# A change to a kernel

A Trainium2 kernel in raw Bass. Each change is traced through the code before it is run; then its result is given, and at the end why.

## The inputs

From the reference program:

~~~python
kernel_name = 'mk_lm_tower_d2_tok_ids256_r4_82a087'
~~~

The reference program's inputs, by name, type and shape:

~~~text
x: int32 [16, 128]
L0_tok_W: float32 [50257, 64]
L0_attn_Wq: float32 [64, 64]
L0_attn_Wk: float32 [64, 64]
L0_attn_Wv: float32 [64, 64]
L0_ffn_gamma: float32 [64]
L0_ffn_beta: float32 [64]
L0_ffn_Wr: float32 [64, 8]
L0_ffn_br: float32 [8]
L0_ffn_W1: float32 [8, 64, 128]
L0_ffn_b1: float32 [8, 128]
L0_ffn_W2: float32 [8, 128, 64]
L0_ffn_b2: float32 [8, 64]
L1_attn_Wq: float32 [64, 64]
L1_attn_bq: float32 [64]
L1_attn_Wk: float32 [64, 64]
L1_attn_bk: float32 [64]
L1_attn_Wv: float32 [64, 64]
L1_attn_bv: float32 [64]
L1_attn_Wg: float32 [64, 192]
L1_attn_bg: float32 [192]
L1_attn_input_bias: float32 [64]
L1_attn_norm_scale: float32 [64]
L1_ffn_route_id: int32 [64]
L1_ffn_Wi: float32 [128, 64]
L1_ffn_bi: float32 [128]
L1_ffn_Wr: float32 [2, 16, 128, 128]
L1_ffn_br: float32 [2, 16, 128]
L1_ffn_Ws: float32 [2, 1, 128, 128]
L1_ffn_bs: float32 [2, 1, 128]
L1_ffn_Wo: float32 [64, 128]
L1_ffn_bo: float32 [64]
~~~

## The kernel

This version passes the check below. Parts that the changes do not touch are left out, as marked.

~~~python
from contextlib import ExitStack
import numpy as np
import concourse.bass as bass
from concourse import mybir
P = 128
B = 16
D = 64
HALVES = 2
Q = 4
BQ = B // Q
PQ = BQ // HALVES
C = BQ * D
E = 8
HID = 128
NE1 = 16
L1 = 2
GROUPS = 64
GT = B * P // GROUPS
GQ = GROUPS // Q
PARTS = 3
LEVELS = 7
EPS = 1e-5
SCALE = D ** -0.5
MASKED = 1e10
ALU = mybir.AluOpType
ACT = mybir.ActivationFunctionType
# ... lines 27 to 29 left out
AX = mybir.AxisListType
C_ID = 0
C_CAUSAL = C_ID + P
C_SUM = C_CAUSAL + P
C_MASK = C_SUM + LEVELS * P
C_TIE = C_MASK + (LEVELS + 1) * P
C_RANK = C_TIE + E * E
C_POS = C_RANK + E
C_HALF = C_POS + D
C_POW = C_HALF + HALVES
C_ROW = C_POW + BQ
N_CONST = C_ROW + 1
(M_V0, M_F, M_I, M_Q, M_K, M_V, M_O) = range(7)
NM = 7
(K_GAMMA, K_BETA, K_BGI, K_IB, K_BGF, K_BQ, K_BK) = range(7)
NK = 7
R_BR = 0
R_NS = R_BR + E
R_BO = R_NS + D
R_BV = R_BO + D
R_BG = R_BV + D
NR = R_BG + D
W_W2 = 0
W_WO = W_W2 + E * D
W_B1 = W_WO + D
W_BI = W_B1 + E
NW = W_BI + 1
# ... lines 57 to 91 left out
def tower(nc, table, tokens, route, consts_d, pick_d, wqk_d, diag_d, wr_d, first_d, cols_d, rows_d, hid_d, b2_d,
          routed_d, shared_d, bias_d, shared_bias_d, out):
    with ExitStack() as ctx:
        def sb(name, shape, dt=F32):
            return ctx.enter_context(nc.sbuf_tensor(name, shape, dt))
        def sem(name):
            return ctx.enter_context(nc.semaphore(name))
        psum = ctx.enter_context(nc.psum_tensor("psum", [P, 8, 512], F32))
        turned_w = psum[:, 1, :].bitcast(BF16)
        consts = sb("consts", [P, N_CONST])
# ... lines 102 to 127 left out
        mv = sb("mv", [P, 4, B, 2])
# ... lines 129 to 132 left out
        xT = norm[:, 1, :]
# ... lines 134 to 142 left out
        logit = sb("logit", [P, 2, BQ, E])
        ge = work[:, 3, 0:2 * BQ * E * E].rearrange("p (a b e j) -> p a b e j", a=2, b=BQ, e=E)
        sel = sb("sel", [P, 2, BQ, E])
        back = sb("back", [P, 2, BQ, E])
# ... lines 147 to 158 left out
        sp = work[:, 3, :]
# ... lines 160 to 169 left out
        G = work[:, 0:4, :].rearrange("p (a n) (m c) -> p a (n m) c", a=2, c=C)
# ... lines 171 to 180 left out
        outs = kT
        tok_in = sem("tok_in")
        consts_in = sem("consts_in")
        small_in = sem("small_in")
        diag_in = sem("diag_in")
        first_in = sem("first_in")
        hid_in = sem("hid_in")
        route_in = sem("route_in")
        slots_in = sem("slots_in")
        embed_in = [sem(f"embed_in{q}") for q in range(Q)]
        out_done = sem("out_done")
        zeroed = sem("zeroed")
        score_w_ps = sem("score_w_ps")
        score_w_ok = sem("score_w_ok")
        setup_ok = sem("setup_ok")
        ln_stats = sem("ln_stats")
        ln_rstd = sem("ln_rstd")
        ln_out = sem("ln_out")
        xT_ps = sem("xT_ps")
        xT_ok = sem("xT_ok")
        z_ps = sem("z_ps")
        z_ok = sem("z_ok")
        pick_in = sem("pick_in")
# ... lines 204 to 262 left out
        a_order = sem("a_order")
        def qs(q):
            return slice(q * C, (q + 1) * C)
        def per_seq(ap, n=BQ, k=D):
            return ap.unsqueeze(2).to_broadcast([P, n, k])
        def repeated(ap, n, k):
            return ap.unsqueeze(1).to_broadcast([P, n, k])
        block = ctx.enter_context(nc.Block())
        @block.sync
        def _(sp):
            sp.dma_start(tok_sb[:, :], tokens).then_inc(tok_in, 16)
            sp.dma_start(wqk[:, :, :], wqk_d).then_inc(small_in, 16)
            sp.dma_start(consts[:, :], consts_d).then_inc(consts_in, 16)
            sp.dma_start(rows[:, :], rows_d.partition_broadcast(P)).then_inc(small_in, 16)
            sp.wait_ge(zeroed, 4)
            for n in range(HALVES):
                part = slice(n * D, (n + 1) * D)
                sp.dma_start(diag[part, :, part], diag_d).then_inc(diag_in, 16)
                sp.dma_start(router_w[part, n * E:(n + 1) * E], wr_d).then_inc(diag_in, 16)
                sp.dma_start(cols[part, :], cols_d).then_inc(diag_in, 16)
                sp.dma_start(first[part, :, :], first_d).then_inc(first_in, 16)
            sp.dma_start(hidw[:, :], hid_d).then_inc(hid_in, 16)
            sp.dma_start(pick[:, :, :].rearrange("p e m -> p (e m)"), pick_d).then_inc(pick_in, 16)
            for n in range(BQ):
                sp.dma_start(b2[n * E:(n + 1) * E, n * D:(n + 1) * D], b2_d).then_inc(pick_in, 16)
            sp.dma_start(route_sb[:, :], route.partition_broadcast(P)).then_inc(route_in, 16)
            sp.dma_start(shared[:, :], shared_d).then_inc(slots_in, 16)
            sp.dma_start(routed[:, :], routed_d).then_inc(slots_in, 16)
            for n in range(PARTS):
                sp.dma_start(bias_rows[32 * n:32 * n + NE1, :], bias_d).then_inc(bias_in, 16)
            sp.dma_start(bias_sh[:, :], shared_bias_d.partition_broadcast(P)).then_inc(bias_in, 16)
            for q in range(Q):
                sp.wait_ge(out_ok, q + 1)
                sp.dma_start(out[q * BQ:(q + 1) * BQ].rearrange("b t d -> t b d"),
                             outs[:, qs(q)].rearrange("p (b d) -> p b d", b=BQ)).then_inc(out_done, 16)
            sp.wait_ge(out_done, 16 * Q)
        @block.gpsimd
        def _(gp):
            def power(n, q, scale, shift, src, wait, done):
                seqs = slice(q * BQ, (q + 1) * BQ)
                gp.wait_ge(*wait)
                nc.gpsimd.tensor_scalar(var[:, n, seqs], src, scale, shift, ALU.mult, ALU.add).then_inc(g_order, 1)
                count[0] += 1
                gp.wait_ge(g_order, count[0])
                nc.gpsimd.tensor_tensor(rstd[:, n, seqs], var[:, n, seqs], consts[:, C_POW:C_POW + BQ],
                                        ALU.pow).then_inc(done, 1)
            count = [0]
            def norm_power(n, q):
                scale, shift = (1.0 + EPS, EPS * EPS) if n == 1 else (1.0, EPS)
                power(n, q, scale, shift, mv[:, n, q * BQ:(q + 1) * BQ, 1], (ln_stats, n * Q + q + 1), ln_rstd)
            gp.wait_ge(tok_in, 16)
            gp.wait_ge(consts_in, 16)
            for q in range(Q):
                for b in range(q * BQ, (q + 1) * BQ):
                    nc.gpsimd.indirect_dma_start(
                        out=h[:, b * D:(b + 1) * D], out_offset=None, in_=table,
                        in_offset=bass.IndirectOffsetOnAxis(ap=tok_sb[:, b:b + 1], axis=0),
                    ).then_inc(embed_in[q], 16)
                if q >= 1:
                    norm_power(0, q - 1)
            norm_power(0, Q - 1)
            for q in range(Q):
                norm_power(1, q)
            gp.wait_ge(slots_in, 32)
            gp.wait_ge(route_in, 16)
            for n in range(L1):
                nc.gpsimd.tensor_tensor(shared[:, n * HID:(n + 1) * HID], shared[:, n * HID:(n + 1) * HID],
                                        ident, ALU.add).then_inc(g_order, 1)
            count[0] += L1
            gp.wait_ge(g_order, count[0])
            W = L1 * HID
            def merge(q):
                slots = (slots_a, slots_b)[q // 2]
                if q >= 2:
                    gp.wait_ge(u_ps, 4 * (q + 1))
                with gp.Fori(0, GQ) as g:
                    expert = gp.value_load(route_sb[0:1, bass.ds(g + q * GQ, 1)], min_val=0, max_val=NE1 - 1)
                    nc.gpsimd.tensor_tensor(slots[:, bass.ds(g * W + q % 2 * GQ * W, W)],
                                            routed[:, bass.ds(expert * W, W)], shared[:, :],
                                            ALU.add).then_inc(slot_ok, 1)
            merge(0)
            merge(1)
            for q in range(Q):
                norm_power(2, q)
            def mask_levels(q):
                gp.wait_ge(score_ok, q + 1)
                if q >= 2:
                    gp.wait_ge(u_ps, 4 * (q - 1))
                for n in range(3, LEVELS + 1):
                    mask = consts[:, C_MASK + n * P:C_MASK + (n + 1) * P]
                    last = nc.gpsimd.tensor_tensor(
                        level_s[:, q % 2, n, :].rearrange("p (b t) -> p b t", b=BQ),
                        score[:, q % 2, :].rearrange("p (b t) -> p b t", b=BQ),
                        repeated(mask, BQ, P), ALU.mult)
                last.then_inc(level_s_ok, 1)
            def rms_power(q):
                power(4, q, 1.0 / D, 1e-8, var[:, 3, q * BQ:(q + 1) * BQ], (ms_ok, q + 1), rms_ok)
            mask_levels(0)
            for i in range(Q):
                if i + 1 < Q:
                    mask_levels(i + 1)
# ... lines 364 to 372 left out
        @block.scalar
        def _(act):
            def copy_xT(n, q):
                act.wait_ge(xT_ps, n * Q + q + 1)
                src = psum[:, q % 2, 0:C]
                if n == 3:
                    copy_apart(src, q, lambda o, i, part: nc.scalar.activation(o, i, ACT.Copy), xT_ok)
                elif n == 1:
                    def affine(o, i, part):
                        return nc.scalar.activation(o, i, ACT.Identity, bias=cols[part, K_BETA:K_BETA + 1],
                                                    scale=cols[part, K_GAMMA:K_GAMMA + 1])
                    affine(xT[:, qs(q)], src, slice(0, P))
                    copy_apart(src, q, affine, xT_ok)
                else:
                    nc.scalar.activation(xT[:, qs(q)], src, ACT.Copy).then_inc(xT_ok, 1)
            def copy_apart(src, q, copy, done):
                for n in range(HALVES):
                    part = slice(n * D, (n + 1) * D)
                    last = copy(apart[part, q, n, :], src[part], part)
                last.then_inc(done, 1)
            def copy_z(q):
                act.wait_ge(z_ps, q + 1)
                copy_apart(psum[:, 2, 0:C], q, lambda o, i, part: nc.scalar.activation(o, i, ACT.Copy), z_ok)
            def softmax_exp(q):
                act.wait_ge(s_bias, q + 1)
                if q >= 2:
                    act.wait_ge(av_ps, q - 1)
                for j in range(BQ):
                    k = q * BQ + j
                    last = nc.scalar.activation(prob[:, q % 2, j, :], sc[:, q % 2, j, :], ACT.Exp,
                                                bias=nbias[:, k:k + 1], scale=SCALE,
                                                accum_out=psums[:, k:k + 1])
                last.then_inc(prob_ok, 1)
            act.wait_ge(diag_in, 16 * 6)
            act.wait_ge(zeroed, 5)
            for i in range(Q + 2):
                if i < Q:
                    copy_xT(0, i)
                if 0 <= i - 1 < Q:
                    copy_z(i - 1)
                if 0 <= i - 2 < Q:
                    softmax_exp(i - 2)
            copy_xT(1, 0)
            def router_tanh(q):
                act.wait_ge(logit_off, q + 1)
                nc.scalar.activation(off[:, q % 2, :, :], off[:, q % 2, :, :], ACT.Tanh).then_inc(tanh_ok, 1)
            def copy_wT(q):
                act.wait_ge(wT_ps, q + 1)
                if q >= 2:
                    act.wait_ge(spread_ps, E * (q - 1))
                    act.wait_ge(y_ps, q - 1)
                nc.scalar.activation(wT_b[0:PARTS * E, q % 2, :], turned_w[0:PARTS * E, 0:512], ACT.Copy)
                nc.scalar.activation(wT_f[0:BQ * E, q % 2, :], psum[0:BQ * E, 1, C:C + P], ACT.Copy).then_inc(wT_ok, 1)
            def gelu(k):
                act.wait_ge(up_ps, k + 1)
                if k >= 4:
                    act.wait_ge(down_ps, k - 3)
                nc.scalar.activation(hid[:, k % 4, :], psum[:, 3 + k % 2, :], ACT.Gelu,
                                     bias=hidw[:, W_B1 + k % E:W_B1 + k % E + 1]).then_inc(up_ok, 1)
            def copy_yT(q):
                act.wait_ge(down_ps, E * (q + 1))
                if q >= 2:
                    act.wait_ge(y_ps, q - 1)
                nc.scalar.activation(yT[:, q % 2, :], psum[:, 7, 0:C], ACT.Copy).then_inc(yT_ok, 1)
            act.wait_ge(hid_in, 16)
            act.wait_ge(zeroed, 6)
            router_tanh(0)
            copy_wT(0)
            for k in range(Q * E):
                q, e = k // E, k % E
                gelu(k)
                if e == 0 and q + 1 < Q:
                    copy_xT(1, q + 1)
                if e == 2 and q >= 1:
                    copy_yT(q - 1)
                if e == 4 and q + 1 < Q:
                    router_tanh(q + 1)
                if e == 7 and q + 1 < Q:
                    copy_wT(q + 1)
            copy_yT(Q - 1)
            act.wait_ge(setup_ok, 1)
            def gates(q):
                act.wait_ge(gates_ps, q + 1)
                nc.scalar.activation(li[:, qs(q)], psum[:, 2 + q % 2 * 3, 0:C], ACT.Tanh, bias=cols2[:, 0:1],
                                     scale=0.1)
                nc.scalar.activation(sp[:, qs(q)], psum[:, 2 + q % 2 * 3, C:2 * C], ACT.Relu,
                                     bias=cols[:, K_BGF:K_BGF + 1])
                nc.scalar.activation(fs[:, qs(q)], psum[:, 2 + q % 2 * 3, C:2 * C], ACT.Abs,
                                     bias=cols[:, K_BGF:K_BGF + 1])
                nc.scalar.activation(kT[:, qs(q)], psum[:, 3 + q % 2 * 3, 0:C], ACT.Identity, bias=cols2[:, 2:3],
                                     scale=SCALE).then_inc(gates_read, 1)
            def copy_score(q):
                act.wait_ge(score_ps, q + 1)
# ... lines 466 to 490 left out
            def decays(q):
                act.wait_ge(expo_ok, q + 1)
                nc.scalar.activation(fs[:, qs(q)], phi[:, qs(q)], ACT.Exp)
                nc.scalar.activation(li[:, qs(q)], li[:, qs(q)], ACT.Exp).then_inc(decay_ok, 1)
# ... lines 495 to 545 left out
        @block.tensor
        def _(pe):
            def transpose_x(n, q):
                k = n * Q + q
                pe.wait_ge(ln_out, k + 1)
                if k >= 2:
                    pe.wait_ge(xT_ok, k - 1)
                for b in range(PQ):
                    last = nc.tensor.transpose(psum[:, q % 2, b * P:(b + 1) * P],
                                               xn[:, q * C + b * P:q * C + (b + 1) * P], ident)
                last.then_inc(xT_ps, 1)
            pe.wait_ge(consts_in, 16)
            pe.wait_ge(small_in, 32)
            for n in range(HALVES):
                last = nc.tensor.matmul(psum[n * D:(n + 1) * D, 7, 0:D], wqk[:, 0, :], wqk[:, 1, :],
                                        start=True, stop=True)
            last.then_inc(score_w_ps, 1)
            def project(q):
                pe.wait_ge(xT_ok, q + 1)
                if q >= 1:
                    pe.wait_ge(z_ok, q)
                nc.tensor.matmul(psum[:, 2, 0:C], score_w[:, :], xT[:, qs(q)], start=True, stop=True).then_inc(z_ps, 1)
            def scores(q):
                pe.wait_ge(z_ok, q + 1)
                if q >= 2:
                    pe.wait_ge(s_masked, q - 1)
                for b in range(PQ):
                    last = nc.tensor.matmul(psum[:, 5 + q % 2, b * 2 * P:(b + 1) * 2 * P],
                                            xT[:, q * C + b * P:q * C + (b + 1) * P],
                                            apart[:, q, :, b * P:(b + 1) * P], start=True, stop=True)
                last.then_inc(s_ps, 1)
                if q >= 2:
                    pe.wait_ge(vs_ok, q - 1)
                for b in range(PQ):
                    last = nc.tensor.matmul(psum[:, 3 + q % 2, b * P:(b + 1) * P],
                                            xT[:, q * C + b * P:q * C + (b + 1) * P], diag[:, M_V0, :],
                                            start=True, stop=True)
                last.then_inc(v_ps, 1)
            def attend(q):
                pe.wait_ge(prob_ok, q + 1)
                pe.wait_ge(vs_ok, q + 1)
                if q >= 1:
                    pe.wait_ge(av_added, q)
                for b in range(PQ):
                    for n in range(HALVES):
                        at = slice(b * P + n * D, b * P + (n + 1) * D)
                        last = nc.tensor.matmul(psum[:, 7, at], prob[:, q % 2, b * HALVES + n, :],
                                                vs[:, q % 2, at], start=True, stop=True)
                last.then_inc(av_ps, 1)
            pe.wait_ge(score_w_ok, 2)
            pe.wait_ge(diag_in, 16 * 6)
            for i in range(Q + 3):
                if i < Q:
                    transpose_x(0, i)
                if 0 <= i - 1 < Q:
                    project(i - 1)
                if 0 <= i - 2 < Q:
                    scores(i - 2)
                if 0 <= i - 3 < Q:
                    attend(i - 3)
            def router(q):
                pe.wait_ge(xT_ok, Q + q + 1)
                if q == 0:
                    pe.wait_ge(xT_ok, Q)
                else:
                    pe.wait_ge(wT_ok, q)
                for b in range(PQ):
                    last = nc.tensor.matmul(psum[:, 1, b * HALVES * E:(b + 1) * HALVES * E],
                                            xT[:, q * C + b * P:q * C + (b + 1) * P], router_w[:, :],
                                            start=True, stop=True)
                last.then_inc(logit_ps, 1)
            def turn_weights(q):
                pe.wait_ge(weights_ok, q + 1)
                for b in range(PQ):
                    for n in range(HALVES):
                        at = (n * PQ + b) * P
                        nc.tensor.transpose(turned_w[0:PARTS * E, at:at + P],
                                            wsplit[:, q % 2, b * HALVES + n, :, :].rearrange("p a e -> p (a e)"),
                                            ident_b)
                nc.tensor.transpose(psum[0:BQ * E, 1, C:C + P],
                                    wfull[:, q % 2, :, :].rearrange("p b e -> p (b e)"), ident).then_inc(wT_ps, 1)
            def up(k):
                if k == 0:
                    pe.wait_ge(first_in, 32)
                    pe.wait_ge(vs_ok, Q)
                if k >= 2:
                    pe.wait_ge(up_ok, k - 1)
                nc.tensor.matmul(psum[:, 3 + k % 2, :], first[:, k % E, :],
                                 apart[:, k // E, :, :].rearrange("p h c -> p (h c)"),
                                 start=True, stop=True).then_inc(up_ps, 1)
            def spread(k):
                if k == 0:
                    pe.wait_ge(s_masked, Q)
                if k % E == 0:
                    pe.wait_ge(wT_ok, k // E + 1)
                if k >= 2:
                    pe.wait_ge(weigh_ok, k - 1)
                nc.tensor.matmul(psum[:, 5 + k % 2, :], pick[:, k % E, :], wT_b[:, k // E % 2, :],
                                 start=True, stop=True).then_inc(spread_ps, 1)
            def down(k):
                pe.wait_ge(weigh_ok, k + 1)
                if k == 0:
                    pe.wait_ge(av_added, Q)
                    pe.wait_ge(hid_in, 16)
                elif k % E == 0:
                    pe.wait_ge(yT_ok, k // E)
                e = k % E
                for n in range(HALVES):
                    last = nc.tensor.matmul(psum[n * D:(n + 1) * D, 7, 0:C],
                                            hidw[:, W_W2 + e * D:W_W2 + (e + 1) * D],
                                            hid[:, k % 4, n * C:(n + 1) * C], start=e == 0, stop=e == E - 1)
                last.then_inc(down_ps, 1)
            def experts_out(q):
                pe.wait_ge(yT_ok, q + 1)
                if q >= 1:
                    pe.wait_ge(y_added, q)
                nc.tensor.matmul(psum[:, 2, 0:C], wT_f[:, q % 2, :], b2[:, :], start=True, stop=False,
                                 skip_group_check=True)
                for b in range(PQ):
                    last = nc.tensor.matmul(psum[:, 2, b * P:(b + 1) * P], yT[:, q % 2, b * P:(b + 1) * P], ident,
                                            start=False, stop=b == PQ - 1, skip_group_check=True)
                last.then_inc(y_ps, 1)
            pe.wait_ge(pick_in, 16 * (1 + BQ))
            transpose_x(1, 0)
            router(0)
            turn_weights(0)
            pe.wait_ge(z_ok, Q)
            for k in range(Q * E + 2):
                q, e = k // E, k % E
                if k < Q * E:
                    up(k)
                    spread(k)
                if k >= 2:
                    down(k - 2)
# ... lines 680 to 682 left out
                    router(q + 1)
                if e == 3 and q >= 1:
                    experts_out(q - 1)
                if e == 6 and q + 1 < Q:
                    turn_weights(q + 1)
            experts_out(Q - 1)
            def gates(q):
                pe.wait_ge(xT_ok, 2 * Q + q + 1)
                if q == 0:
                    pe.wait_ge(y_added, Q)
                    pe.wait_ge(up_ok, Q * E)
                    pe.wait_ge(weigh_ok, Q * E)
                    pe.wait_ge(yT_ok, Q)
                if q >= 2:
                    pe.wait_ge(gates_read, q - 1)
                for k, (bank, at) in zip((M_I, M_F, M_K), ((2, 0), (2, C), (3, 0))):
                    nc.tensor.matmul(psum[:, bank + q % 2 * 3, at:at + C], diag[:, k, :], xT[:, qs(q)],
                                     start=True, stop=True)
                if q >= 1:
                    pe.wait_ge(q_ok, q)
                last = nc.tensor.matmul(psum[:, 4, 0:C], diag[:, M_Q, :], xT[:, qs(q)], start=True, stop=True)
                last.then_inc(gates_ps, 1)
                if q >= 1:
                    pe.wait_ge(vo_ok, q)
                for b in range(PQ):
                    last = nc.tensor.matmul(psum[:, 7, b * 2 * P:(b + 1) * 2 * P],
                                            xT[:, q * C + b * P:q * C + (b + 1) * P],
                                            diag[:, M_V:M_O + 1, :].rearrange("p m c -> p (m c)"),
                                            start=True, stop=True)
                last.then_inc(vo_ps, 1)
            def score(q):
                pe.wait_ge(gates_read, q + 1)
                pe.wait_ge(q_ok, q + 1)
                if q < 2:
                    pe.wait_ge(gates_read, Q)
                else:
                    pe.wait_ge(score_ok, q - 1)
                for b in range(PQ):
                    last = nc.tensor.matmul(psum[:, 5 + q % 2, b * 2 * P:(b + 1) * 2 * P],
                                            kT[:, q * C + b * P:q * C + (b + 1) * P],
                                            apart[:, q, :, b * P:(b + 1) * P], start=True, stop=True)
                last.then_inc(score_ps, 1)
# ... lines 725 to 756 left out
            def arguments(q, n):
                k = 4 * q + n
                if q == 0 and n == 0:
                    pe.wait_ge(decay_t, Q)
                    pe.wait_ge(xT_ok, 3 * Q)
                if k >= 2:
                    pe.wait_ge(G_ok, k - 1)
                for j in range(min(2, LEVELS - 2 * n)):
                    at = C_SUM + (2 * n + j) * P
                    last = nc.tensor.matmul(psum[:, k % 2, j * C:(j + 1) * C], consts[:, at:at + P],
                                            phi_t[:, q, :], start=True, stop=True)
                last.then_inc(arg_ps, 1)
# ... lines 769 to 793 left out
                if i < 2:
                    score(i + 2)
            def feed_first(q):
                pe.wait_ge(xT_ok, 3 * Q + q + 1)
                if q == 0:
                    pe.wait_ge(u_read, 4 * Q)
                else:
                    pe.wait_ge(f0_ok, q)
                nc.tensor.matmul(psum[:, 2, :], first[:, E, :], apart[:, q, :, :].rearrange("p h c -> p (h c)"),
                                 start=True, stop=True).then_inc(f0_ps, 1)
# ... lines 804 to 866 left out
        def _(dve):
            count = [0]
            def link(ins):
                count[0] += 1
                ins.then_inc(v_order, 1)
                dve.wait_ge(v_order, count[0])
# ... lines 873 to 895 left out
            def feed_biases():
                dve.wait_ge(route_in, 16)
                link(nc.vector.tensor_copy(route_f[:, :], route_sb[:, :]))
                nc.vector.tensor_scalar(one_hot[:, :].rearrange("p (g t) -> p g t", g=GROUPS),
                                        per_seq(route_f[:, :], GROUPS, GT), consts[:, C_ROW:C_ROW + 1], None,
                                        ALU.is_equal).then_inc(hot_ok, 1)
                dve.wait_ge(bias_in, 16 * (PARTS + 1))
                link(nc.vector.tensor_tensor(bias_rows[:, :], bias_rows[:, :], bias_sh[:, :], ALU.add))
                for n, spans in enumerate((((0, P),), ((32, 64), (64, P)), ((64, P),))):
                    for lo, hi in spans:
                        if n > 0:
                            link(nc.vector.tensor_tensor(bias_rows[lo:hi, :], bias_rows[lo:hi, :],
                                                         bias_b[lo:hi, :], ALU.subtract))
                        link(nc.vector.tensor_copy(bias_b[lo:hi, :], bias_rows[lo:hi, :]))
                nc.vector.memset(route_f[:, 0:1], 0.0).then_inc(hot_ok, 1)
            def stats(n, q):
                for b in range(q * BQ, (q + 1) * BQ):
                    last = nc.vector.bn_stats(bn[:, b, :], h[:, b * D:(b + 1) * D])
                link(last)
                for b in range(q * BQ, (q + 1) * BQ):
                    last = nc.vector.bn_aggr(mv[:, n, b, :], bn[:, b, :])
                last.then_inc(ln_stats, 1)
            def normalise(n, q):
                dve.wait_ge(ln_rstd, n * Q + q + 1)
                for b in range(q * BQ, (q + 1) * BQ):
                    last = nc.vector.tensor_scalar(xn[:, b * D:(b + 1) * D], h[:, b * D:(b + 1) * D],
                                                   mv[:, n, b, 0:1], rstd[:, n, b:b + 1], ALU.subtract, ALU.mult)
                last.then_inc(ln_out, 1)
            def embed(q):
                dve.wait_ge(embed_in[q], 16 * BQ)
                link(nc.vector.tensor_tensor(h[:, qs(q)].rearrange("p (b d) -> p b d", b=BQ),
                                             h[:, qs(q)].rearrange("p (b d) -> p b d", b=BQ),
                                             repeated(consts[:, C_POS:C_POS + D], BQ, D), ALU.add))
                stats(0, q)
            def softmax_bias(q):
                dve.wait_ge(s_ps, q + 1)
                if q >= 2:
                    dve.wait_ge(prob_ok, q - 1)
                nc.vector.tensor_tensor(sc[:, q % 2, :, :],
                                        psum[:, 5 + q % 2, :].rearrange("p (b t) -> p b t", b=BQ),
                                        repeated(consts[:, C_CAUSAL:C_CAUSAL + P], BQ, P),
                                        ALU.subtract).then_inc(s_masked, 1)
                dve.wait_ge(s_masked, q + 1)
                seqs = slice(q * BQ, (q + 1) * BQ)
                link(nc.vector.tensor_reduce(nmax[:, seqs], sc[:, q % 2, :, :], AX.X, ALU.max, negate=True))
                nc.vector.tensor_scalar(nbias[:, seqs], nmax[:, seqs], SCALE, None, ALU.mult).then_inc(s_bias, 1)
            def scale_v(q):
                seqs = slice(q * BQ, (q + 1) * BQ)
                dve.wait_ge(prob_ok, q + 1)
                link(nc.vector.reciprocal(rsum[:, seqs], psums[:, seqs]))
                dve.wait_ge(v_ps, q + 1)
                if q >= 2:
                    dve.wait_ge(av_ps, q - 1)
                nc.vector.tensor_tensor(vs[:, q % 2, :].rearrange("p (b d) -> p b d", b=BQ),
                                        psum[:, 3 + q % 2, 0:C].rearrange("p (b d) -> p b d", b=BQ),
                                        per_seq(rsum[:, seqs]), ALU.mult).then_inc(vs_ok, 1)
            def add_attention(q):
                dve.wait_ge(av_ps, q + 1)
                nc.vector.tensor_tensor(h[:, qs(q)], psum[:, 7, 0:C], h[:, qs(q)], ALU.add).then_inc(av_added, 1)
                dve.wait_ge(av_added, q + 1)
                stats(1, q)
            dve.wait_ge(consts_in, 16)
            for i in range(Q + 4):
                if i < Q:
                    embed(i)
                if 0 <= i - 1 < Q:
                    normalise(0, i - 1)
                if 0 <= i - 3 < Q:
                    softmax_bias(i - 3)
                if 0 <= i - 4 < Q:
                    scale_v(i - 4)
                    add_attention(i - 4)
                if 0 <= i - 5 < Q:
                    normalise(1, i - 5)
            normalise(1, Q - 1)
            def choose(q):
                a = q % 2
                lg, cmp, se, bk = logit[:, a], ge[:, a], sel[:, a], back[:, a]
                dve.wait_ge(logit_ps, q + 1)
                link(nc.vector.tensor_tensor(lg, psum[:, 1, 0:BQ * E].rearrange("p (b e) -> p b e", b=BQ),
                                             repeated(rows[:, R_BR:R_BR + E], BQ, E), ALU.add))
                link(nc.vector.tensor_tensor(cmp, lg.unsqueeze(2).to_broadcast([P, BQ, E, E]),
                                             lg.unsqueeze(3).to_broadcast([P, BQ, E, E]), ALU.is_ge))
                flat = cmp.rearrange("p b e j -> p b (e j)")
                link(nc.vector.tensor_tensor(flat, flat, repeated(consts[:, C_TIE:C_TIE + E * E], BQ, E * E),
                                             ALU.mult))
                nc.vector.tensor_reduce(se, cmp, AX.X, ALU.add)
                link(nc.vector.tensor_reduce(bk, cmp.rearrange("p b e j -> p b j e"), AX.X, ALU.add))
                link(nc.vector.tensor_tensor(se, se, bk, ALU.subtract))
                link(nc.vector.tensor_tensor(se, se, repeated(consts[:, C_RANK:C_RANK + E], BQ, E), ALU.is_lt))
                link(nc.vector.tensor_tensor(bk, se, lg, ALU.mult))
                link(nc.vector.tensor_reduce(lsum[:, a, :], bk, AX.X, ALU.add))
                link(nc.vector.tensor_scalar(lsum[:, a, :], lsum[:, a, :], 0.5, None, ALU.mult))
                nc.vector.tensor_tensor(off[:, a], lg, per_seq(lsum[:, a, :], BQ, E), ALU.subtract).then_inc(logit_off, 1)
            def weights(q):
                a = q % 2
                dve.wait_ge(tanh_ok, q + 1)
                if q >= 2:
                    dve.wait_ge(wT_ps, q - 1)
                link(nc.vector.tensor_scalar(off[:, a], off[:, a], 0.5, 0.5, ALU.mult, ALU.add))
                link(nc.vector.tensor_tensor(wfull[:, a], off[:, a], sel[:, a], ALU.mult))
                link(nc.vector.tensor_copy(wsplit[:, a, :, 0, :], wfull[:, a]))
                link(nc.vector.tensor_tensor(wrest[:, a], wfull[:, a], wsplit[:, a, :, 0, :], ALU.subtract))
                link(nc.vector.tensor_copy(wsplit[:, a, :, 1, :], wrest[:, a]))
                link(nc.vector.tensor_tensor(wrest[:, a], wrest[:, a], wsplit[:, a, :, 1, :], ALU.subtract))
                nc.vector.tensor_copy(wsplit[:, a, :, 2, :], wrest[:, a]).then_inc(weights_ok, 1)
            def weigh(k):
                dve.wait_ge(up_ok, k + 1)
                dve.wait_ge(spread_ps, k + 1)
                nc.vector.tensor_tensor(hid[:, k % 4, :], psum[:, 5 + k % 2, :], hid[:, k % 4, :],
                                        ALU.mult).then_inc(weigh_ok, 1)
            def add_experts(q):
                dve.wait_ge(y_ps, q + 1)
                nc.vector.tensor_tensor(h[:, qs(q)], psum[:, 2, 0:C], h[:, qs(q)], ALU.add).then_inc(y_added, 1)
                dve.wait_ge(y_added, q + 1)
                stats(2, q)
            choose(0)
            weights(0)
            for k in range(Q * E):
                q, e = k // E, k % E
                weigh(k)
                if e == 2 and q + 1 < Q:
                    choose(q + 1)
                if e == 4 and q + 1 < Q:
                    weights(q + 1)
                if e == 3 and q >= 1:
                    add_experts(q - 1)
                if e == 5 and q >= 1:
                    normalise(2, q - 1)
            feed_biases()
            add_experts(Q - 1)
# ... lines 1027 to 1041 left out
                def two(tile):
                    return tile[:, qs(q)].rearrange("p (b t) -> p b t", b=PQ)
# ... lines 1044 to 1118 left out
            def add_recurrence(q):
                seqs = slice(q * BQ, (q + 1) * BQ)
                g3 = gated[:, q % 2, :].rearrange("p (b d) -> p b d", b=BQ)
                dve.wait_ge(rms_ok, q + 1)
                link(nc.vector.tensor_tensor(g3, g3, per_seq(rstd[:, 4, seqs]), ALU.mult))
                link(nc.vector.tensor_tensor(g3, g3, repeated(rows[:, R_NS:R_NS + D], BQ, D), ALU.mult))
                link(nc.vector.tensor_tensor(h[:, qs(q)], h[:, qs(q)], gated[:, q % 2, :], ALU.add))
                stats(3, q)
# ... lines 1127 to 1138 left out
            add_recurrence(Q - 1)
            normalise(3, Q - 2)
            normalise(3, Q - 1)
            dve.wait_ge(ln_out, 4 * Q)
            for q in range(Q):
                last = nc.vector.tensor_tensor(h[:, qs(q)].rearrange("p (b d) -> p b d", b=BQ),
                                               h[:, qs(q)].rearrange("p (b d) -> p b d", b=BQ),
# ... lines 1146 to 1161 left out
def kernel(**inputs):
# ... lines 1163 to 1191 left out
    for name, x in arrays.items():
        x = np.ascontiguousarray(x)
        feeds[f"in_{name}"] = x
        args.append(nc.dram_tensor(f"in_{name}", x.shape, mybir.dt.from_np(x.dtype), kind="ExternalInput").ap())
    out = nc.dram_tensor("out_0", (B, P, D), F32, kind="ExternalOutput").ap()
# ... lines 1197 to 1200 left out
~~~

## The check

Each version is built for the chip and then run in the instruction-level simulator with its race detector on. The run must end, and the outputs must be finite and agree with the reference within bounds. A version can fail by a data race, a semaphore race, a deadlock, NaN or inf, wrong values, a read of memory that it has not written, or a refusal by the build. The simulator fills memory that was never written with NaN and refuses most reads of bytes that still belong to an earlier tile.

## Change 1, to the kernel above

~~~diff
--- before.py
+++ after.py
@@ -30,15 +30,15 @@
 AX = mybir.AxisListType
 C_ID = 0
 C_CAUSAL = C_ID + P
-C_SUM = C_CAUSAL + P
-C_MASK = C_SUM + LEVELS * P
-C_TIE = C_MASK + (LEVELS + 1) * P
+C_TIE = C_CAUSAL + P
 C_RANK = C_TIE + E * E
 C_POS = C_RANK + E
 C_HALF = C_POS + D
 C_POW = C_HALF + HALVES
 C_ROW = C_POW + BQ
-N_CONST = C_ROW + 1
+C_SUM = C_ROW + 1
+C_MASK = C_SUM + LEVELS * P
+N_CONST = C_MASK + (LEVELS + 1) * P
 (M_V0, M_F, M_I, M_Q, M_K, M_V, M_O) = range(7)
 NM = 7
 (K_GAMMA, K_BETA, K_BGI, K_IB, K_BGF, K_BQ, K_BK) = range(7)
@@ -181,6 +181,7 @@
         outs = kT
         tok_in = sem("tok_in")
         consts_in = sem("consts_in")
+        levels_in = sem("levels_in")
         small_in = sem("small_in")
         diag_in = sem("diag_in")
         first_in = sem("first_in")
@@ -272,7 +273,7 @@
         def _(sp):
             sp.dma_start(tok_sb[:, :], tokens).then_inc(tok_in, 16)
             sp.dma_start(wqk[:, :, :], wqk_d).then_inc(small_in, 16)
-            sp.dma_start(consts[:, :], consts_d).then_inc(consts_in, 16)
+            sp.dma_start(consts[:, 0:C_SUM], consts_d[:, 0:C_SUM]).then_inc(consts_in, 16)
             sp.dma_start(rows[:, :], rows_d.partition_broadcast(P)).then_inc(small_in, 16)
             sp.wait_ge(zeroed, 4)
             for n in range(HALVES):
@@ -283,6 +284,7 @@
                 sp.dma_start(first[part, :, :], first_d).then_inc(first_in, 16)
             sp.dma_start(hidw[:, :], hid_d).then_inc(hid_in, 16)
             sp.dma_start(pick[:, :, :].rearrange("p e m -> p (e m)"), pick_d).then_inc(pick_in, 16)
+            sp.wait_ge(embed_in[Q - 1], 16 * BQ)
             for n in range(BQ):
                 sp.dma_start(b2[n * E:(n + 1) * E, n * D:(n + 1) * D], b2_d).then_inc(pick_in, 16)
             sp.dma_start(route_sb[:, :], route.partition_broadcast(P)).then_inc(route_in, 16)
@@ -291,6 +293,7 @@
             for n in range(PARTS):
                 sp.dma_start(bias_rows[32 * n:32 * n + NE1, :], bias_d).then_inc(bias_in, 16)
             sp.dma_start(bias_sh[:, :], shared_bias_d.partition_broadcast(P)).then_inc(bias_in, 16)
+            sp.dma_start(consts[:, C_SUM:], consts_d[:, C_SUM:]).then_inc(levels_in, 16)
             for q in range(Q):
                 sp.wait_ge(out_ok, q + 1)
                 sp.dma_start(out[q * BQ:(q + 1) * BQ].rearrange("b t d -> t b d"),
@@ -310,18 +313,24 @@
             def norm_power(n, q):
                 scale, shift = (1.0 + EPS, EPS * EPS) if n == 1 else (1.0, EPS)
                 power(n, q, scale, shift, mv[:, n, q * BQ:(q + 1) * BQ, 1], (ln_stats, n * Q + q + 1), ln_rstd)
-            gp.wait_ge(tok_in, 16)
-            gp.wait_ge(consts_in, 16)
-            for q in range(Q):
+            def gather(q):
                 for b in range(q * BQ, (q + 1) * BQ):
                     nc.gpsimd.indirect_dma_start(
                         out=h[:, b * D:(b + 1) * D], out_offset=None, in_=table,
                         in_offset=bass.IndirectOffsetOnAxis(ap=tok_sb[:, b:b + 1], axis=0),
                     ).then_inc(embed_in[q], 16)
-                if q >= 1:
-                    norm_power(0, q - 1)
-            norm_power(0, Q - 1)
-            for q in range(Q):
+            gp.wait_ge(tok_in, 16)
+            gather(0)
+            gather(1)
+            gp.wait_ge(consts_in, 16)
+            norm_power(0, 0)
+            gather(2)
+            norm_power(0, 1)
+            gather(3)
+            norm_power(0, 2)
+            norm_power(1, 0)
+            norm_power(0, 3)
+            for q in range(1, Q):
                 norm_power(1, q)
             gp.wait_ge(slots_in, 32)
             gp.wait_ge(route_in, 16)
@@ -331,18 +340,17 @@
             count[0] += L1
             gp.wait_ge(g_order, count[0])
             W = L1 * HID
-            def merge(q):
+            def merge(q, first_g=0, n_g=GQ):
                 slots = (slots_a, slots_b)[q // 2]
                 if q >= 2:
                     gp.wait_ge(u_ps, 4 * (q + 1))
-                with gp.Fori(0, GQ) as g:
+                with gp.Fori(first_g, first_g + n_g) as g:
                     expert = gp.value_load(route_sb[0:1, bass.ds(g + q * GQ, 1)], min_val=0, max_val=NE1 - 1)
                     nc.gpsimd.tensor_tensor(slots[:, bass.ds(g * W + q % 2 * GQ * W, W)],
                                             routed[:, bass.ds(expert * W, W)], shared[:, :],
                                             ALU.add).then_inc(slot_ok, 1)
-            merge(0)
-            merge(1)
             for q in range(Q):
+                merge(q // 2, q % 2 * (GQ // 2), GQ // 2)
                 norm_power(2, q)
             def mask_levels(q):
                 gp.wait_ge(score_ok, q + 1)
@@ -357,6 +365,7 @@
                 last.then_inc(level_s_ok, 1)
             def rms_power(q):
                 power(4, q, 1.0 / D, 1e-8, var[:, 3, q * BQ:(q + 1) * BQ], (ms_ok, q + 1), rms_ok)
+            gp.wait_ge(levels_in, 16)
             mask_levels(0)
             for i in range(Q):
                 if i + 1 < Q:
@@ -405,13 +414,12 @@
                 last.then_inc(prob_ok, 1)
             act.wait_ge(diag_in, 16 * 6)
             act.wait_ge(zeroed, 5)
-            for i in range(Q + 2):
+            for i in range(Q + 1):
                 if i < Q:
                     copy_xT(0, i)
-                if 0 <= i - 1 < Q:
-                    copy_z(i - 1)
-                if 0 <= i - 2 < Q:
-                    softmax_exp(i - 2)
+                    copy_z(i)
+                if i >= 1:
+                    softmax_exp(i - 1)
             copy_xT(1, 0)
             def router_tanh(q):
                 act.wait_ge(logit_off, q + 1)
@@ -436,19 +444,22 @@
                 nc.scalar.activation(yT[:, q % 2, :], psum[:, 7, 0:C], ACT.Copy).then_inc(yT_ok, 1)
             act.wait_ge(hid_in, 16)
             act.wait_ge(zeroed, 6)
+            gelu(0)
+            gelu(1)
             router_tanh(0)
             copy_wT(0)
-            for k in range(Q * E):
+            copy_xT(1, 1)
+            for k in range(2, Q * E):
                 q, e = k // E, k % E
                 gelu(k)
-                if e == 0 and q + 1 < Q:
-                    copy_xT(1, q + 1)
-                if e == 2 and q >= 1:
+                if e == 1:
+                    copy_wT(q)
+                    if q + 1 < Q:
+                        copy_xT(1, q + 1)
+                if e == 3 and q >= 1:
                     copy_yT(q - 1)
-                if e == 4 and q + 1 < Q:
+                if e == 7 and q + 1 < Q:
                     router_tanh(q + 1)
-                if e == 7 and q + 1 < Q:
-                    copy_wT(q + 1)
             copy_yT(Q - 1)
             act.wait_ge(setup_ok, 1)
             def gates(q):
@@ -594,15 +605,13 @@
                 last.then_inc(av_ps, 1)
             pe.wait_ge(score_w_ok, 2)
             pe.wait_ge(diag_in, 16 * 6)
-            for i in range(Q + 3):
+            for i in range(Q + 2):
+                if i >= 2:
+                    attend(i - 2)
                 if i < Q:
                     transpose_x(0, i)
-                if 0 <= i - 1 < Q:
-                    project(i - 1)
-                if 0 <= i - 2 < Q:
-                    scores(i - 2)
-                if 0 <= i - 3 < Q:
-                    attend(i - 3)
+                    project(i)
+                    scores(i)
             def router(q):
                 pe.wait_ge(xT_ok, Q + q + 1)
                 if q == 0:
@@ -628,6 +637,8 @@
                 if k == 0:
                     pe.wait_ge(first_in, 32)
                     pe.wait_ge(vs_ok, Q)
+                if k % E == 0:
+                    pe.wait_ge(xT_ok, Q + k // E + 1)
                 if k >= 2:
                     pe.wait_ge(up_ok, k - 1)
                 nc.tensor.matmul(psum[:, 3 + k % 2, :], first[:, k % E, :],
@@ -668,12 +679,15 @@
             pe.wait_ge(pick_in, 16 * (1 + BQ))
             transpose_x(1, 0)
             router(0)
+            up(0)
+            up(1)
             turn_weights(0)
             pe.wait_ge(z_ok, Q)
             for k in range(Q * E + 2):
                 q, e = k // E, k % E
+                if k + 2 < Q * E:
+                    up(k + 2)
                 if k < Q * E:
-                    up(k)
                     spread(k)
                 if k >= 2:
                     down(k - 2)
@@ -683,7 +697,7 @@
                     router(q + 1)
                 if e == 3 and q >= 1:
                     experts_out(q - 1)
-                if e == 6 and q + 1 < Q:
+                if e == 7 and q + 1 < Q:
                     turn_weights(q + 1)
             experts_out(Q - 1)
             def gates(q):
@@ -757,6 +771,7 @@
             def arguments(q, n):
                 k = 4 * q + n
                 if q == 0 and n == 0:
+                    pe.wait_ge(levels_in, 16)
                     pe.wait_ge(decay_t, Q)
                     pe.wait_ge(xT_ok, 3 * Q)
                 if k >= 2:
@@ -955,22 +970,21 @@
                 dve.wait_ge(av_added, q + 1)
                 stats(1, q)
             dve.wait_ge(consts_in, 16)
-            for i in range(Q + 4):
+            for i in range(Q + 2):
                 if i < Q:
                     embed(i)
+                if i >= 2:
+                    scale_v(i - 2)
+                    add_attention(i - 2)
+                if i < Q:
+                    normalise(0, i)
                 if 0 <= i - 1 < Q:
-                    normalise(0, i - 1)
-                if 0 <= i - 3 < Q:
-                    softmax_bias(i - 3)
-                if 0 <= i - 4 < Q:
-                    scale_v(i - 4)
-                    add_attention(i - 4)
-                if 0 <= i - 5 < Q:
-                    normalise(1, i - 5)
-            normalise(1, Q - 1)
-            def choose(q):
+                    softmax_bias(i - 1)
+                if i >= 2:
+                    normalise(1, i - 2)
+            def compare(q):
                 a = q % 2
-                lg, cmp, se, bk = logit[:, a], ge[:, a], sel[:, a], back[:, a]
+                lg, cmp = logit[:, a], ge[:, a]
                 dve.wait_ge(logit_ps, q + 1)
                 link(nc.vector.tensor_tensor(lg, psum[:, 1, 0:BQ * E].rearrange("p (b e) -> p b e", b=BQ),
                                              repeated(rows[:, R_BR:R_BR + E], BQ, E), ALU.add))
@@ -979,10 +993,16 @@
                 flat = cmp.rearrange("p b e j -> p b (e j)")
                 link(nc.vector.tensor_tensor(flat, flat, repeated(consts[:, C_TIE:C_TIE + E * E], BQ, E * E),
                                              ALU.mult))
+            def rank(q):
+                a = q % 2
+                cmp, se, bk = ge[:, a], sel[:, a], back[:, a]
                 nc.vector.tensor_reduce(se, cmp, AX.X, ALU.add)
                 link(nc.vector.tensor_reduce(bk, cmp.rearrange("p b e j -> p b j e"), AX.X, ALU.add))
                 link(nc.vector.tensor_tensor(se, se, bk, ALU.subtract))
                 link(nc.vector.tensor_tensor(se, se, repeated(consts[:, C_RANK:C_RANK + E], BQ, E), ALU.is_lt))
+            def centre(q):
+                a = q % 2
+                lg, se, bk = logit[:, a], sel[:, a], back[:, a]
                 link(nc.vector.tensor_tensor(bk, se, lg, ALU.mult))
                 link(nc.vector.tensor_reduce(lsum[:, a, :], bk, AX.X, ALU.add))
                 link(nc.vector.tensor_scalar(lsum[:, a, :], lsum[:, a, :], 0.5, None, ALU.mult))
@@ -1009,18 +1029,24 @@
                 nc.vector.tensor_tensor(h[:, qs(q)], psum[:, 2, 0:C], h[:, qs(q)], ALU.add).then_inc(y_added, 1)
                 dve.wait_ge(y_added, q + 1)
                 stats(2, q)
-            choose(0)
+            compare(0)
+            rank(0)
+            centre(0)
             weights(0)
             for k in range(Q * E):
                 q, e = k // E, k % E
                 weigh(k)
                 if e == 2 and q + 1 < Q:
-                    choose(q + 1)
+                    compare(q + 1)
+                if e == 3 and q + 1 < Q:
+                    rank(q + 1)
                 if e == 4 and q + 1 < Q:
+                    centre(q + 1)
+                if e == 6 and q + 1 < Q:
                     weights(q + 1)
-                if e == 3 and q >= 1:
+                if e == 5 and q >= 1:
                     add_experts(q - 1)
-                if e == 5 and q >= 1:
+                if e == 7 and q >= 1:
                     normalise(2, q - 1)
             feed_biases()
             add_experts(Q - 1)
~~~

### Trace

1. The hunks, in order.
 - Constants: `C_SUM` and `C_MASK` move behind `C_ROW`. The total width is unchanged.
 - New semaphore `levels_in`.
 - Sync: the `consts` load is split at `C_SUM`. A wait on `embed_in[Q - 1]` stands before the `b2` loads, and the second part of `consts` is loaded late.
 - GpSimd: gathers are hoisted, and `norm_power(1, 0)` moves before `norm_power(0, 3)`. `merge` is cut into halves, and `levels_in` is waited on before `mask_levels(0)`.
 - Scalar: the attention loop is shortened; gelu, `copy_wT`, `copy_xT`, `copy_yT` and `router_tanh` are reordered.
 - Tensor: the attention loop is reordered with `attend` first, `up` runs two ahead with a new `xT_ok` wait, `turn_weights` moves to e == 7, and `arguments` waits on `levels_in`.
 - Vector: the attention loop becomes `range(Q + 2)`, `choose` is split in three, and the expert loop positions move.

2. Constants. The first part holds ident, causal, tie, rank, pos, half, pow and row. `embed`, `softmax_bias`, `power` and the transposes read only those, behind `consts_in`. The printed readers of the second part are `mask_levels` and `arguments`, and each has a `levels_in` wait before it. The host side (`shape_constants`) and any masking of levels 0 to 2 are left out, so nothing is concluded about them.

3. Does the new sync wait on `embed_in[3] >= 64` close a cycle? `gather(3)` follows `norm_power(0, 1)`, which needs `ln_stats >= 2`. That needs `embed(1)`, which needs `embed_in[1]`, and `gather(1)` is issued before any statistic is awaited. None of these needs `b2`, `route_sb` or `routed`. PE waits for `pick_in` only after its attention loop. This wait can be met.

4. Vector attention loop by hand, Q = 4.
 - i=0: `embed(0)`, `normalise(0,0)`.
 - i=1: `embed(1)`, `normalise(0,1)`, `softmax_bias(0)`.
 - i=2: `embed(2)`, `scale_v(0)`, `add_attention(0)`, `normalise(0,2)`, `softmax_bias(1)`, `normalise(1,0)`.
 - i=3: `embed(3)`, `scale_v(1)`, `add_attention(1)`, `normalise(0,3)`, `softmax_bias(2)`, `normalise(1,1)`.
 - i=4: `scale_v(2)`, `add_attention(2)`, `softmax_bias(3)`, `normalise(1,2)`.
 - i=5: `scale_v(3)`, `add_attention(3)`, `normalise(1,3)`.
 
 `stats(n, q)` ends with one `last.then_inc(ln_stats, 1)`. The values of `ln_stats` are therefore: stats(0,0) gives 1, (0,1) gives 2, (0,2) gives 3, (1,0) gives 4, (0,3) gives 5, (1,1) gives 6.

5. Are the earlier trips reachable across engines?
 - PE i=0: `transpose_x(0,0)` needs `ln_out >= 1`, then `project(0)` needs `xT_ok >= 1`, then `scores(0)` needs `z_ok >= 1`. ACT i=0 does `copy_xT(0,0)`, `copy_z(0)`, which supplies both.
 - PE i=1 does the same for q=1. `normalise(0,1)` precedes `softmax_bias(0)`, which needs `s_ps >= 1`, already given by `scores(0)`.
 - ACT i=1: `copy_xT(0,1)`, `copy_z(1)`, `softmax_exp(0)` on `s_bias >= 1`. Met.
 - PE i=2: `attend(0)` needs `prob_ok >= 1` and `vs_ok >= 1`. DVE i=2 `scale_v(0)` needs `prob_ok >= 1` and `v_ps >= 1`, then gives `vs_ok` 1. `add_attention(0)` gets `av_ps` 1 and `stats(1,0)` brings `ln_stats` to 4.
 
 Everything up to here runs.

6. Do banks conflict in those trips? `transpose_x` uses banks 0 and 1, z uses bank 2, v uses 3 and 4, scores use 5 and 6, and attend uses 7. `project(1)` rewrites bank 2 after `pe.wait_ge(z_ok, q)` with q=1. `transpose_x(0,2)` rewrites bank 0 after `xT_ok >= 1`. `attend(0)` rewrites bank 7, last read before `score_w_ok >= 2`. No unordered pair appears in this prefix.

7. GpSimd side, with the counts the waits ask for. `norm_power(n, q)` waits for `ln_stats >= n * Q + q + 1` and ends with one increment of `ln_rstd`.
 - `norm_power(0, 0)`: `ln_stats >= 1`, gives `ln_rstd` 1.
 - `gather(2)`, `norm_power(0, 1)`: `>= 2`, gives 2.
 - `gather(3)`, `norm_power(0, 2)`: `>= 3`, gives 3.
 - `norm_power(1, 0)`: `>= 1 * 4 + 0 + 1 = 5`, would give 4.
 - `norm_power(0, 3)`: `>= 4`, would give 5.

8. Can DVE pass the end of i=2? `normalise(0, 2)` waits for `ln_rstd >= 3`, which is met. `softmax_bias(1)` waits for `s_ps >= 2`, given by PE `scores(1)` in its trip i=1. It then reaches `normalise(1, 0)`, whose first line is `dve.wait_ge(ln_rstd, n * Q + q + 1)`, that is `ln_rstd >= 5`. At this point `ln_rstd` is 3. The increments to 4 and 5 come from `norm_power(1, 0)` and `norm_power(0, 3)`.

9. Can GpSimd supply them? It stands in `norm_power(1, 0)` at `ln_stats >= 5`. `ln_stats` is 4: three layer-0 statistics and `stats(1,0)`. The fifth increment is `stats(0, 3)` inside `embed(3)`, which DVE issues only in trip i=3, behind the wait in step 8. The first formulas were written for an order in which all four layer-0 quarters come before layer 1. Here (1,0) is fourth and (0,3) fifth in both queues, but the thresholds still say 5 for (1,0) and 4 for (0,3).

10. Could another increment rescue either count? `ln_stats` is raised only by `stats` in the printed lines. Later `stats` calls sit further down the same DVE stream. `ln_rstd` is raised through the `done` argument of `power`, whose printed callers are `norm_power` (`ln_rstd`) and `rms_power` (`rms_ok`), all on the blocked GpSimd stream. Neither helper is altered by the diff. The cycle is closed: DVE waits for GpSimd's 5, GpSimd waits for DVE's 5.

11. Remaining places, briefly. PE `transpose_x(0, 3)` waits for `ln_out >= 4`, a value that `normalise(1, 0)` would supply before `normalise(0, 3)`, so that threshold is also mismatched; but `normalise(1, 0)` never starts. The `merge` halves cover groups 0..7, 8..15 of q=0 and then q=1, the same slots as before. `up(k)` takes `xT_ok >= Q + k // E + 1` at each new quarter, so `apart` is read after its copy. `gelu(0)` and `gelu(1)` are fed by `up(0)` and `up(1)`. All of these lie behind the stopped engines.

12. Weighing. The cycle depends on no timing: both streams reach it on every schedule, after a prefix in which no race or bad read shows. The `ln_out` mismatch and any unseen mask readers come later in time. The forecast is a hang in the attention phase, with DVE stopped at `ln_rstd >= 5` and GpSimd at `ln_stats >= 5`, and the other engines waiting behind them.

Verdict before the run: it deadlocks (chance of passing: 3 in 100).

### Result

The version deadlocked.

~~~text
DeadlockException: Deadlock detected!
simulate(): machine quiescent with 30 timeline(s) still parked — deadlock:
  core 0 I-154: parked on SemWait { wait: SyncWait { sync_type: semaphore, id: 118, ant_name: Some("ln_stats"), wait_mode: sem_ge_imm, wait_value: Some(5), wait_reg: None }, receive_overhead_ns: 35 }
  core 0 I-1955: parked on SemWait { wait: SyncWait { sync_type: semaphore, id: 119, ant_name: Some("ln_rstd"), wait_mode: sem_ge_imm, wait_value: Some(5), wait_reg: None }, receive_overhead_ns: 7 }
[cut]
~~~

## Trying a fix

Steps 8 and 9 found this: `ln_rstd` 5 is the wait of `normalise(1, 0)`, and `ln_stats` 5 that of `norm_power(1, 0)`. Quarter (1,0) now comes fourth and (0,3) fifth. The repair swaps these two counts, including on `ln_out` from step 11.

~~~diff
--- before.py
+++ after.py
@@ -269,4 +269,7 @@
         def repeated(ap, n, k):
             return ap.unsqueeze(1).to_broadcast([P, n, k])
+        def ln_count(n, q):
+            k = n * Q + q
+            return {Q - 1: Q + 1, Q: Q}.get(k, k + 1)
         block = ctx.enter_context(nc.Block())
         @block.sync
@@ -313,5 +316,5 @@
             def norm_power(n, q):
                 scale, shift = (1.0 + EPS, EPS * EPS) if n == 1 else (1.0, EPS)
-                power(n, q, scale, shift, mv[:, n, q * BQ:(q + 1) * BQ, 1], (ln_stats, n * Q + q + 1), ln_rstd)
+                power(n, q, scale, shift, mv[:, n, q * BQ:(q + 1) * BQ, 1], (ln_stats, ln_count(n, q)), ln_rstd)
             def gather(q):
                 for b in range(q * BQ, (q + 1) * BQ):
@@ -559,5 +562,5 @@
             def transpose_x(n, q):
                 k = n * Q + q
-                pe.wait_ge(ln_out, k + 1)
+                pe.wait_ge(ln_out, ln_count(n, q))
                 if k >= 2:
                     pe.wait_ge(xT_ok, k - 1)
@@ -932,5 +935,5 @@
                 last.then_inc(ln_stats, 1)
             def normalise(n, q):
-                dve.wait_ge(ln_rstd, n * Q + q + 1)
+                dve.wait_ge(ln_rstd, ln_count(n, q))
                 for b in range(q * BQ, (q + 1) * BQ):
                     last = nc.vector.tensor_scalar(xn[:, b * D:(b + 1) * D], h[:, b * D:(b + 1) * D],
~~~

All three counters rise in the order (0,2), (1,0), (0,3), (1,1). With 4 for (1,0) and 5 for (0,3), each wait names its own increment, and `transpose_x(0, 3)` cannot read its quarter early. Every other threshold is unchanged. The printed expert loops show no second cycle. Any left-out readers of mask levels 0 to 2, and the left-out place of `transpose_x(1, q + 1)`, remain the main risks. Chance of passing: 80 in 100.

The patched version passed the check.

The run confirms that the three swapped counts end the hang and that nothing behind it fails the check, in the simulator only, not on a chip. It cures the fault: each of the three waits again names its own increment, and no overlap or part of the change is given up. The `ln_out` count was not tested alone. `ln_count` fits only this order of quarters; another interleaving would need it rewritten.

## Why change 1 failed

A wait on a counter shared by several phases names one increment only through the order in which the phases raise it. The formula `n * Q + q + 1` is right only if every layer-0 quarter increments before any layer-1 quarter. This rule comes from the code.

In the kernel before the change the formulas held, because `embed(3)` preceded `add_attention(0)` and every `norm_power(0, q)` preceded `norm_power(1, 0)`.

A chip would be harmed: both engines wait for increments that nobody can issue, and the Trainium skill's page on debugging hangs lists unsatisfiable semaphore waits as a cause.

The trace in hindsight. The forecast of the trace was right, and steps 7 to 9 decided it.

Step 10 rested partly on left-out lines of both streams, since only the printed callers were counted; the result settles that doubt. Step 6 placed the last read of bank 7 before `score_w_ok >= 2`, but the reader is not printed.

The second fault, in step 11, is real in the code: the count 4 on `ln_out` could be met by `normalise(1, 0)` before `normalise(0, 3)` wrote its quarter of `xn`. The failing version stopped before reaching it, so no run showed it alone. In the patched version `transpose_x(0, 3)` waits for 5, which only `normalise(0, 3)` can supply.

To carry over. When a change interleaves phases that share one counting semaphore, list the increments in the new issue order and compare each wait's formula with them: thresholds of the form `n * Q + q + 1` all name their own increments only while all increments of one phase on that counter come before the first of the next. The other work of the phases may overlap. Check every semaphore in the chain, since one mismatch can hang and another can let a reader through early.
